# Attention stage: folding all key-tile pairs by accumulating DMA, with new semaphore accounting for the denominator sums

A Trainium2 kernel in raw Bass, reviewed for correctness before it was run.

## The reference

~~~python
import numpy as np
import jax
import jax.numpy as jnp
def _softmax(x, axis=-1):
    return jax.nn.softmax(x, axis=axis)
def _gelu(x):
    return jax.nn.gelu(x, approximate=True)
def _silu(x):
    return jax.nn.silu(x)
def _sigmoid(x):
    return jax.nn.sigmoid(x)
def _layernorm(x, axis=-1, eps=1e-05):
    m = jnp.mean(x, axis=axis, keepdims=True)
    v = jnp.var(x, axis=axis, keepdims=True)
    return (x - m) / jnp.sqrt(v + eps)
def _scatter_add(tgt, idx, src, axis=0):
    return tgt.at[idx].add(src)
def _segment_sum(src, seg, n):
    return jax.ops.segment_sum(src, seg, n)
kernel_name = 'mk_cond_seq_d1_seqx_r2_8a3083'
def setup_inputs(seed: int=0):
    np.random.seed(seed)
    _w = jnp.asarray
    def _rec_inputs():
        import jax
        import jax.numpy as jnp
        _rk = jax.random.key(seed)
        x = -0.0002928 + 1 * jax.random.normal(jax.random.fold_in(_rk, 1), (2, 2048, 512), jnp.float32)
        _lenS = 2048 - jax.random.randint(jax.random.fold_in(_rk, 7), (2,), 0, max(1, 2048 // 4) + 1, jnp.int32)
        _lenS2 = 2048 - jax.random.randint(jax.random.fold_in(_rk, 8), (2,), 0, max(1, 2048 // 4) + 1, jnp.int32)
        cond_1024 = 0.000887014 + 1.03683 * jax.random.normal(jax.random.fold_in(_rk, 11), (2, 512), jnp.float32)
        return (x, cond_1024)
    x, cond_1024 = _rec_inputs()
    def _L0_cond_setup():
        import jax, jax.numpy as jnp
        import numpy as np
        EPS = float(np.finfo(np.float32).eps)
        def _rmsnorm(x, g):
            return x * jax.lax.rsqrt(jnp.mean(x * x, axis=-1, keepdims=True) + EPS) * g
        def _silu(x):
            return x * jax.nn.sigmoid(x)
        def _swiglu(x):
            a, gate = jnp.split(x, 2, axis=-1)
            return a * _silu(gate)
        def _rope(x):
            T, hd = (x.shape[1], x.shape[-1])
            inv_freq = 1.0 / 10000.0 ** (jnp.arange(0, hd, 2, dtype=jnp.float32) / hd)
            ang = jnp.arange(T, dtype=jnp.float32)[:, None] * inv_freq[None, :]
            cos = jnp.cos(ang)[None, :, None, :]
            sin = jnp.sin(ang)[None, :, None, :]
            x0, x1 = (x[..., 0::2], x[..., 1::2])
            o0 = x0 * cos - x1 * sin
            o1 = x1 * cos + x0 * sin
            return jnp.stack([o0, o1], axis=-1).reshape(x.shape)
        def _mha(x, w_qkv, b_qkv, w_ao, b_ao, n_head):
            B, T, C = x.shape
            hd = C // n_head
            qkv = x @ w_qkv + b_qkv
            q, k, v = jnp.split(qkv, 3, axis=-1)
            q = _rope(q.reshape(B, T, n_head, hd)).transpose(0, 2, 1, 3)
            k = _rope(k.reshape(B, T, n_head, hd)).transpose(0, 2, 1, 3)
            v = v.reshape(B, T, n_head, hd).transpose(0, 2, 1, 3)
            attn = jnp.einsum('bhqd,bhkd->bhqk', q, k) * (1.0 / np.sqrt(hd))
            attn = jax.nn.softmax(attn, axis=-1)
            out = jnp.einsum('bhqk,bhkd->bhqd', attn, v)
            out = out.transpose(0, 2, 1, 3).reshape(B, T, C)
            return out @ w_ao + b_ao
        def _ffn(x, w_fc, b_fc, w_fo, b_fo):
            return _swiglu(x @ w_fc + b_fc) @ w_fo + b_fo
        key = jax.random.key(seed)
        ks = jax.random.split(key, 10)
        B, T, D, H = (2, 1024, 512, 16)
        s = 0.02
        return {'x': jax.random.normal(ks[0], (B, T, D), jnp.float32), 'time_emb': jax.random.normal(ks[1], (B, D), jnp.float32), 'g1': jnp.ones((D,), jnp.float32), 'g2': jnp.ones((D,), jnp.float32), 'w_qkv': jax.random.normal(ks[2], (D, 3 * D), jnp.float32) * s, 'b_qkv': jnp.zeros((3 * D,), jnp.float32), 'w_ao': jax.random.normal(ks[3], (D, D), jnp.float32) * s, 'b_ao': jnp.zeros((D,), jnp.float32), 'w_fc': jax.random.normal(ks[4], (D, 8 * D), jnp.float32) * s, 'b_fc': jnp.zeros((8 * D,), jnp.float32), 'w_fo': jax.random.normal(ks[5], (4 * D, D), jnp.float32) * s, 'b_fo': jnp.zeros((D,), jnp.float32), 'w_t1': jax.random.normal(ks[6], (D, 2 * D), jnp.float32) * s, 'b_t1': jnp.zeros((2 * D,), jnp.float32), 'w_t2': jax.random.normal(ks[7], (D, 4 * D), jnp.float32) * s, 'b_t2': jnp.zeros((4 * D,), jnp.float32)}
    _L0_cond_all = _L0_cond_setup()
    _L0_cond_in = {k: v for k, v in _L0_cond_all.items() if k in ('g1', 'g2', 'w_qkv', 'b_qkv', 'w_ao', 'b_ao', 'w_fc', 'b_fc', 'w_fo', 'b_fo', 'w_t1', 'b_t1', 'w_t2', 'b_t2')}
    del _L0_cond_all
    return {'x': x, 'cond_1024': cond_1024, 'L0_cond_g1': _L0_cond_in['g1'], 'L0_cond_g2': _L0_cond_in['g2'], 'L0_cond_w_qkv': _L0_cond_in['w_qkv'], 'L0_cond_b_qkv': _L0_cond_in['b_qkv'], 'L0_cond_w_ao': _L0_cond_in['w_ao'], 'L0_cond_b_ao': _L0_cond_in['b_ao'], 'L0_cond_w_fc': _L0_cond_in['w_fc'], 'L0_cond_b_fc': _L0_cond_in['b_fc'], 'L0_cond_w_fo': _L0_cond_in['w_fo'], 'L0_cond_b_fo': _L0_cond_in['b_fo'], 'L0_cond_w_t1': _L0_cond_in['w_t1'], 'L0_cond_b_t1': _L0_cond_in['b_t1'], 'L0_cond_w_t2': _L0_cond_in['w_t2'], 'L0_cond_b_t2': _L0_cond_in['b_t2']}
def reference(x, cond_1024, L0_cond_g1, L0_cond_g2, L0_cond_w_qkv, L0_cond_b_qkv, L0_cond_w_ao, L0_cond_b_ao, L0_cond_w_fc, L0_cond_b_fc, L0_cond_w_fo, L0_cond_b_fo, L0_cond_w_t1, L0_cond_b_t1, L0_cond_w_t2, L0_cond_b_t2):
    import jax
    import jax.numpy as jnp
    def _L0_cond_ref(x, time_emb, g1, g2, w_qkv, b_qkv, w_ao, b_ao, w_fc, b_fc, w_fo, b_fo, w_t1, b_t1, w_t2, b_t2):
        import jax, jax.numpy as jnp
        import numpy as np
        EPS = float(np.finfo(np.float32).eps)
        def _rmsnorm(x, g):
            return x * jax.lax.rsqrt(jnp.mean(x * x, axis=-1, keepdims=True) + EPS) * g
        def _silu(x):
            return x * jax.nn.sigmoid(x)
        def _swiglu(x):
            a, gate = jnp.split(x, 2, axis=-1)
            return a * _silu(gate)
        def _rope(x):
            T, hd = (x.shape[1], x.shape[-1])
            inv_freq = 1.0 / 10000.0 ** (jnp.arange(0, hd, 2, dtype=jnp.float32) / hd)
            ang = jnp.arange(T, dtype=jnp.float32)[:, None] * inv_freq[None, :]
            cos = jnp.cos(ang)[None, :, None, :]
            sin = jnp.sin(ang)[None, :, None, :]
            x0, x1 = (x[..., 0::2], x[..., 1::2])
            o0 = x0 * cos - x1 * sin
            o1 = x1 * cos + x0 * sin
            return jnp.stack([o0, o1], axis=-1).reshape(x.shape)
        def _mha(x, w_qkv, b_qkv, w_ao, b_ao, n_head):
            B, T, C = x.shape
            hd = C // n_head
            qkv = x @ w_qkv + b_qkv
            q, k, v = jnp.split(qkv, 3, axis=-1)
            q = _rope(q.reshape(B, T, n_head, hd)).transpose(0, 2, 1, 3)
            k = _rope(k.reshape(B, T, n_head, hd)).transpose(0, 2, 1, 3)
            v = v.reshape(B, T, n_head, hd).transpose(0, 2, 1, 3)
            attn = jnp.einsum('bhqd,bhkd->bhqk', q, k) * (1.0 / np.sqrt(hd))
            attn = jax.nn.softmax(attn, axis=-1)
            out = jnp.einsum('bhqk,bhkd->bhqd', attn, v)
            out = out.transpose(0, 2, 1, 3).reshape(B, T, C)
            return out @ w_ao + b_ao
        def _ffn(x, w_fc, b_fc, w_fo, b_fo):
            return _swiglu(x @ w_fc + b_fc) @ w_fo + b_fo
        n_head = 16
        tp = _swiglu(time_emb @ w_t1 + b_t1) @ w_t2 + b_t2
        shift1, scale1, shift2, scale2 = jnp.split(tp, 4, axis=-1)
        h = _rmsnorm(x, g1) * (1.0 + scale1[:, None, :]) + shift1[:, None, :]
        x = x + _mha(h, w_qkv, b_qkv, w_ao, b_ao, n_head)
        h = _rmsnorm(x, g2) * (1.0 + scale2[:, None, :]) + shift2[:, None, :]
        x = x + _ffn(h, w_fc, b_fc, w_fo, b_fo)
        return x
    x = _L0_cond_ref(x, cond_1024, L0_cond_g1, L0_cond_g2, L0_cond_w_qkv, L0_cond_b_qkv, L0_cond_w_ao, L0_cond_b_ao, L0_cond_w_fc, L0_cond_b_fc, L0_cond_w_fo, L0_cond_b_fo, L0_cond_w_t1, L0_cond_b_t1, L0_cond_w_t2, L0_cond_b_t2)
    return x
_drawn_inputs = setup_inputs
def setup_inputs(seed=0):
    import zlib
    import numpy as np
    out = dict(_drawn_inputs(seed))
    spreads = {'L0_cond_g1': (1.0, 0.6),
     'L0_cond_g2': (1.0, 0.559),
     'L0_cond_b_qkv': (0.0, 0.1),
     'L0_cond_b_ao': (0.0, 0.8),
     'L0_cond_b_fc': (0.0, 0.8),
     'L0_cond_b_fo': (0.0, 0.8),
     'L0_cond_b_t1': (0.0, 0.8),
     'L0_cond_b_t2': (0.0, 0.284)}
    factors = {'cond_1024': 3.461, 'L0_cond_w_t1': 3.496, 'L0_cond_w_t2': 3.227}
    for name, (base, spread) in spreads.items():
        noise = np.random.default_rng([zlib.crc32(name.encode()), seed]).standard_normal(out[name].shape)
        drawn = base * np.exp(spread * noise) if base else spread * noise
        out[name] = jnp.asarray(drawn.astype(out[name].dtype))
    for name, factor in factors.items():
        out[name] = (out[name] * factor).astype(out[name].dtype)
    return out
~~~

## The kernel before

This version passed the check below.

Parts that the change does not touch are left out, as marked.

~~~python
from contextlib import ExitStack
import concourse.bass as bass
from concourse import mybir
F32 = mybir.dt.float32
F32R = mybir.dt.float32r
ALU = mybir.AluOpType
ACT = mybir.ActivationFunctionType
AX = mybir.AxisListType
NB, T, D, H = 2, 2048, 512, 16
HD = D // H
F = 4 * D
P = 128
KT = D // P
TB = 512
SUB = TB // P
NJ = T // TB
GH = P // HD
NG = NB * H // GH
NK = T // P
UNITS = NG * NJ
EPS = 1.1920928955078125e-07
SCALE = 1.0 / HD ** 0.5
C_BT1, C_BT2, C_G1, C_G2, C_BQK, C_COND, C_BFC = 0, 8, 24, 28, 32, 40, 48
C_ALL = C_BFC + 2 * F // P
A1, B1, A2, B2 = range(4)
def f32(ap):
    return ap.bitcast(F32)
class Memory:
    def __init__(self, nc, stack, stage):
        self.nc, self.stack, self.stage = nc, stack, stage
    def sb(self, name, shape, dt=F32):
        return self.stack.enter_context(self.nc.sbuf_tensor(f"{self.stage}_{name}", shape, dt))
    def ps(self, name, banks):
        return self.stack.enter_context(self.nc.psum_tensor(f"{self.stage}_{name}", [P, banks, 512], F32))
    def sem(self, name):
        return self.stack.enter_context(self.nc.semaphore(f"{self.stage}_{name}"))
def rms_newton(dve, ms, r, y, e, sqrt_done, n, own, base, rstd_ready):
# ... lines 38 to 43 left out
    dve.wait_ge(own, base + 3)
    dve.tensor_scalar(e[:], e[:], -0.5, 1.5, ALU.mult, ALU.add).then_inc(own, 1)
    dve.wait_ge(own, base + 4)
    dve.tensor_tensor(y[:], y[:], e[:], ALU.mult).then_inc(rstd_ready, 1)
def stage_p(nc, io, keep):
    with ExitStack() as stack:
# ... lines 50 to 119 left out
        def _(dve):
# ... lines 121 to 137 left out
            dve.tensor_tensor(hb[:], ps[:, 1, 0:2 * KT * NB].rearrange("p (n b) -> p n b", b=NB),
                              chan[:, C_BT1:C_BT1 + 8].unsqueeze(2).broadcast_to([P, 8, NB]), ALU.add).then_inc(hb_ready, 1)
            dve.wait_ge(gate_ready, 1)
            dve.tensor_tensor(zt[:], hb[:, 0:KT, :], gate[:], ALU.mult).then_inc(zt_ready, 1)
            dve.wait_ge(t2_done, 1)
            link(dve.tensor_tensor(tp[:], ps[:, 0, 256:256 + 4 * KT * NB].rearrange("p (n b) -> p n b", b=NB),
                                   chan[:, C_BT2:C_BT2 + 16].unsqueeze(2).broadcast_to([P, 16, NB]), ALU.add))
            for b in range(NB):
                for shift, a, g in ((0, A1, C_G1), (2 * KT, A2, C_G2)):
                    link(dve.tensor_scalar(cond_ab[:, b, a, :], tp[:, shift + KT:shift + 2 * KT, b], 1.0, None, ALU.add))
                    link(dve.tensor_tensor(cond_ab[:, b, a, :], cond_ab[:, b, a, :], chan[:, g:g + KT], ALU.mult))
                    link(dve.tensor_copy(cond_ab[:, b, a + 1, :], tp[:, shift:shift + KT, b]))
def stage_a(nc, io, keep, scratch):
    with ExitStack() as stack:
# ... lines 152 to 174 left out
        NT = 2 * KT
# ... lines 176 to 185 left out
        def _(sp):
# ... lines 187 to 192 left out
            def body(it, s, more):
                blk = 2 * it + s
                for t in range(NT):
# ... lines 196 to 199 left out
                    sp.dma_start(scratch["qk_lo"][t // KT, s * KT + t % KT, :, bass.ds(it * TB, TB)], f32(q_lo[:, t % 2, :])).then_inc(stored[t % 2], 16)
                if more and not (isinstance(it, int) and s == 0):
                    sp.wait_ge(xn_done, SUB * (blk + 2))
                    sp.dma_start(x[:], xv[s, it + 1]).then_inc(x_in, 16)
# ... lines 204 to 211 left out
        def _(act):
            act.sem_inc(q_ready, 4)
            act.sem_inc(hhi_done, 2)
            def squares(n):
                act.wait_ge(x_in, 16 * (n + 1))
                if not (isinstance(n, int) and n == 0):
                    act.wait_ge(xT_done, KT * n)
                for i in range(SUB):
# ... lines 220 to 280 left out
        def _(dve):
# ... lines 282 to 286 left out
            dve.sem_inc(v_ready, 2)
            def means(n):
                dve.wait_ge(ss_done, n + 1)
                dve.tensor_scalar(ms[:], ss[:], 1.0 / D, EPS, ALU.mult, ALU.add).then_inc(ms_ready, 1)
            def rstd(n):
                rms_newton(dve, ms, root, y, e, sqrt_done, n + 1, own, 4 * n, rstd_ready)
            def modulate(n, s, lo=0, hi=KT + 1):
                for c in range(lo, hi):
                    item = KT * n + c
                    if c < KT:
                        dve.wait_ge(xT_done, item + 1)
                        dve.wait_ge(hhi_done, item + 1)
                        dve.wait_ge(h_ready, item + 1)
                        dve.tensor_scalar(hf[:, c % 2, :], ps_t[:, c % 2, :], cond_ab[:, s, A1, c:c + 1],
                                          cond_ab[:, s, B1, c:c + 1], ALU.mult, ALU.add).then_inc(hf_ready, 1)
                    if c:
                        dve.wait_ge(hhi_done, item + 2)
                        dve.tensor_tensor(h_lo[s][:, c - 1, :], hf[:, (c - 1) % 2, :], f32(h_hi[s][:, c - 1, :]),
                                          ALU.subtract).then_inc(h_ready, 1)
            means(0)
            rstd(0)
            modulate(0, 0)
            swap = [i ^ 1 for i in range(32)]
            def body(it, s, more):
                blk = 2 * it + s
                def split_lo(t):
                    tile = NT * blk + t
                    dve.wait_ge(hi_ready, tile + 1)
                    dve.tensor_tensor(q_lo[:, t % 2, :], qc[:, t % 2, :], f32(q_hi[:, t % 2, :]), ALU.subtract).then_inc(lo_ready, 1)
                for t in range(NT):
                    tile = NT * blk + t
                    dve.wait_ge(qp_ready, tile + 1)
                    dve.wait_ge(q_ready, tile + 1 + 4)
                    dve.nop(nofuse=True)
                    dve.stream_shuffle(rot[:, t % 2, :], q[:, t % 2, :], swap).then_inc(shuf_done, 1)
                    if t:
                        split_lo(t - 1)
                    dve.wait_ge(shuf_done, tile + 1 + 2)
                    dve.tensor_tensor(rot[:, t % 2, :], rot[:, t % 2, :], sin[:, bass.ds(it * TB, TB)], ALU.mult).then_inc(rs_ready, 1)
                    if more:
                        if t == 2:
                            means(blk + 1)
                        if t == 3:
                            rstd(blk + 1)
                    dve.wait_ge(rs_ready, tile + 1)
                    dve.wait_ge(qc_ready, tile + 1 + 2)
                    dve.tensor_tensor(qc[:, t % 2, :], qc[:, t % 2, :], rot[:, t % 2, :], ALU.add).then_inc(qp_ready, 1)
                split_lo(NT - 1)
                if more:
                    modulate(blk + 1, 1 - s, 0, 2)
                for i in range(SUB):
                    if i == 2 and more:
                        modulate(blk + 1, 1 - s, 2)
                    dve.wait_ge(v_ps, SUB * blk + i + 1 + 4)
                    dve.wait_ge(v_stored[i % 2], 16 * (SUB // 2 * blk + i // 2 + 1))
                    dve.tensor_tensor(vsb[:, i % 2, :], ps_v[:, i % 2, :], bv[:], ALU.add).then_inc(v_ready, 1)
            run(dve, body)
        @block.tensor
        def _(pe):
            pe.sem_inc(v_ps, 4)
            def transposes(n, lo, hi, first=False):
                pe.wait_ge(xn_done, SUB * (n + 1))
                for c in range(lo, hi):
                    if not (first and c < 2):
                        pe.wait_ge(hf_ready, KT * n + c + 1)
                    for i in range(SUB):
                        last = pe.transpose(ps_t[:, c % 2, i * P:(i + 1) * P], xn[:, i, c * P:(c + 1) * P], ident[:])
                    last.then_inc(xT_done, 1)
            transposes(0, 0, KT, first=True)
            def body(it, s, more):
                blk = 2 * it + s
                pe.wait_ge(h_ready, KT * (blk + 1) + 2)
                for t in range(NT):
                    pe.wait_ge(q_ready, NT * blk + t + 1)
                    n = 0
                    for k in range(KT):
                        for w, h in ((w_hi, h_hi), (w_hi, h_lo), (w_lo, h_hi)):
                            last = pe.matmul(ps_qk[:, t % 4, :], w[:, k, t * P:(t + 1) * P], h[s][:, k, :],
                                             start=n == 0, stop=n == 3 * KT - 1)
                            n += 1
                    last.then_inc(qk_ps, 1)
                if more:
                    transposes(blk + 1, 0, 2)
                for i in range(SUB):
                    if i == 2 and more:
                        transposes(blk + 1, 2, KT)
                    pe.wait_ge(v_ready, SUB * blk + i + 1)
                    n = 0
                    for k in range(KT):
                        for w, h in ((w_hi, h_hi), (w_lo, h_hi), (w_hi, h_lo)):
                            last = pe.matmul(ps_v[:, i % 2, :], h[s][:, k, i * P:(i + 1) * P], w[:, k, 2 * D:3 * D],
                                             start=n == 0, stop=n == 3 * KT - 1)
                            n += 1
                    last.then_inc(v_ps, 1)
            run(pe, body)
PAIRS = NK // 2 - 1
ADDS = PAIRS + 1
RING = 8
LEAD = 2
EARLY = 4
def stage_b(nc, io, keep, scratch):
    with ExitStack() as stack:
        m = Memory(nc, stack, "b")
        ident, ones = keep["ident"], keep["ones"]
        KR, QR = 3 * HD, 3 * HD + 2
        ks = [m.sb(f"ks{i}", [QR, GH, T], F32R) for i in range(2)]
        qs = [m.sb(f"qs{i}", [QR, GH, TB], F32R) for i in range(4)]
        vg = [m.sb(f"vg{i}", [P, NK, P]) for i in range(2)]
        pt = m.sb("pt", [P, RING, GH, TB])
        acc = [m.sb(f"acc{i}", [P, GH, TB]) for i in range(2)]
        one_rows = pt[0:2, 0:T // TB].rearrange("p r h n -> p (r h n)")
        mpart = [m.sb(f"mpart{i}", [P, GH * SUB, 4]) for i in range(2)]
        mneg = m.sb("mneg", [P, GH * SUB])
        m_hi = m.sb("m_hi", [GH * SUB, P], F32R)
        m_lo = m.sb("m_lo", [GH * SUB, P], F32R)
        o_sb, d_sb = (m.sb(n, [P, TB]) for n in ("o_sb", "d_sb"))
        dcol = m.sb("dcol", [P, GH * TB // P])
        ps_s, ps_m, ps_o, ps_d = m.ps("s", LEAD), m.ps("m", EARLY), m.ps("o", 1), m.ps("d", 1)
        k_in, v_in, m_in = ([m.sem(f"{n}{i}") for i in range(2)] for n in ("k_in", "v_in", "m_in"))
        q_in = [m.sem(f"q_in{i}") for i in range(4)]
        pair_in = [m.sem(f"pair_in{i}") for i in range(2)]
        names = ("ones_in", "st_done", "p_ready", "pv_done", "max_ps", "max_done", "mneg_ready", "mT_ps", "mhi_ready",
                 "mlo_ready", "o_init", "o_read", "d_ps", "d_read", "recip", "o_stored", "pool_added", "ones_ready",
                 "m_out", "d_out", "dcol_in", "r_out")
        (ones_in, st_done, p_ready, pv_done, max_ps, max_done, mneg_ready, mT_ps, mhi_ready,
         mlo_ready, o_init, o_read, d_ps, d_read, recip, o_stored, pool_added, ones_ready,
         m_out, d_out, dcol_in, r_out) = (m.sem(n) for n in names)
        ITEMS = GH * SUB * 4
        ORDER, TURN = "smsmmsms", 10
        PER = ITEMS // NK
        AHEAD = PER * (NK - TURN)
        assert ORDER.count("m") == PER and ORDER.count("s") == GH
        D_AT = 7
        def added(u, n):
            return ADDS * u + ADDS + (n + 3 if n < PAIRS - 1 else 2 + ADDS)
        STEPS = GH * NK
        assert ITEMS == STEPS
        qk_hi = scratch["qk_hi"].rearrange("k g (h d) n -> k g d h n", h=GH)
        qk_lo = scratch["qk_lo"].rearrange("k g (h d) n -> k g d h n", h=GH)
        block = stack.enter_context(nc.Block())
        def run(eng, body):
            with eng.Fori(0, UNITS // 8) as pair:
                for j in range(8):
                    body(8 * pair + j, pair, j)
        @block.sync
        def _(sp):
            sp.sem_inc(o_stored, 16)
            sp.sem_inc(d_out, 16)
            sp.sem_inc(r_out, 16 * GH)
            def load_keys(G, i, r, half):
                src = qk_hi if r != 1 else qk_lo
                heads = slice(GH // 2 * half, GH // 2 * (half + 1))
                sp.dma_start(f32(ks[i][r * HD:(r + 1) * HD, heads, :]), src[1, G][:, heads, :]).then_inc(k_in[i], 16)
            def load_values(G, i, half):
                part = slice(NK // 2 * half, NK // 2 * (half + 1))
                sp.dma_start(vg[i][:, part, :], scratch["v"][G][:, part, :]).then_inc(v_in[i], 16)
            def load_piece(j, G, i, step):
                piece = 3 * (j % 4) + step
                if piece < 6:
                    load_keys(G, i, piece // 2, piece % 2)
                elif piece < 8:
                    load_values(G, i, piece % 2)
            def load_queries(G, c, i):
                for r, src in enumerate((qk_hi, qk_hi, qk_lo)):
                    sp.dma_start(f32(qs[i][r * HD:(r + 1) * HD, :, :]), src[0, G, :, :, c * TB:(c + 1) * TB]).then_inc(q_in[i], 16)
            def load_maxima(n, i, qslot):
                for row, (src, ready, credit) in enumerate(((m_hi, mhi_ready, 0), (m_lo, mlo_ready, 1))):
                    sp.wait_ge(ready, n + 1 + credit)
                    sp.dma_start(scratch["m"][i, row].rearrange("(r p) -> r p", p=P), f32(src[:])).then_inc(m_out, 16)
                sp.wait_ge(m_out, 32 * (n + 1))
                sp.dma_start(f32(qs[qslot][KR:QR, :, :]).rearrange("r h n -> r (h n)"), scratch["m"][i]).then_inc(m_in[i], 16)
            def store_output(n, G, c):
                sp.wait_ge(o_read, n + 1)
                sp.dma_start(scratch["o"][G, :, c * TB:(c + 1) * TB], o_sb[:]).then_inc(o_stored, 16)
            def spread_denominators(n):
                sp.wait_ge(d_read, n + 2)
                sp.dma_start(scratch["d"], d_sb[0:P:HD, :]).then_inc(d_out, 16)
                sp.wait_ge(d_out, 16 * (n + 2))
                sp.wait_ge(r_out, 16 * GH * (n + 1))
                sp.dma_start(dcol[:], scratch["d"].rearrange("h (r c) -> (h r) c", r=HD)).then_inc(dcol_in, 16)
            def store_reciprocals(n, G, c):
                sp.wait_ge(recip, n + 1)
                dst = scratch["r"][G, :, c * TB:(c + 1) * TB].rearrange("h (r c) -> h r c", r=HD)
                for h in range(GH):
                    sp.dma_start(dst[h], dcol[h * HD:(h + 1) * HD, :]).then_inc(r_out, 16)
            load_queries(0, 0, 0)
            for half in range(2):
                for r in range(3):
                    load_keys(0, 0, r, half)
            for half in range(2):
                load_values(0, 0, half)
            sp.wait_ge(ones_ready, 1)
            for i in range(2):
                sp.dma_start(f32(ks[i][KR:QR, :, :]).rearrange("r h n -> r (h n)"), one_rows).then_inc(ones_in, 16)
            load_queries(0, 1, 1)
            load_maxima(0, 0, 0)
            def body(u, pair, j):
                sp.wait_ge(st_done, STEPS * (u + 1))
                load_queries((2 * pair + (j + 2) // 4) % NG, (j + 2) % 4, (j + 2) % 4)
                nG, ni = (2 * pair + j // 4 + 1) % NG, (j // 4 + 1) % 2
                G, c = (2 * pair + (j + 7) // 4 + NG - 2) % NG, (j + 3) % 4
                store_output(u, G, c)
                sp.wait_ge(pv_done, NK * u + RING - 1 + 3)
                load_piece(j, nG, ni, 0)
                sp.wait_ge(pv_done, NK * u + RING - 1 + 6)
                load_piece(j, nG, ni, 1)
                spread_denominators(u)
                load_maxima(u + 1, (j + 1) % 2, (j + 1) % 4)
                load_piece(j, nG, ni, 2)
                store_reciprocals(u, G, c)
            run(sp, body)
            store_output(UNITS, NG - 1, NJ - 1)
            spread_denominators(UNITS)
            store_reciprocals(UNITS, NG - 1, NJ - 1)
            sp.wait_ge(o_stored, 16 * (UNITS + 2))
            sp.wait_ge(r_out, 16 * GH * (UNITS + 2))
            sp.wait_ge(m_in[0], 16 * (UNITS // 2 + 1))
            for i in range(2):
                sp.wait_ge(q_in[i], 48 * (UNITS // 4 + 1))
            sp.wait_ge(k_in[0], 96 * (NG // 2 + 1))
            sp.wait_ge(v_in[0], 32 * (NG // 2 + 1))
        @block.scalar
        def _(act):
            act.sem_inc(p_ready, STEPS)
            act.sem_inc(d_read, 1)
            def read_products(u):
                act.wait_ge(pv_done, NK * u + RING - 1)
                act.wait_ge(o_stored, 16 * (u + 1))
                act.activation(o_sb[:], ps_o[:, 0, :], ACT.Copy).then_inc(o_read, 1)
            def read_denominators(u):
                act.wait_ge(d_ps, u + 1 + 1)
                act.wait_ge(d_out, 16 * (u + 1))
                act.activation(d_sb[:], ps_d[:, 0, :], ACT.Copy).then_inc(d_read, 1)
            def slot_free(u, kt, pair, j):
                act.wait_ge(pv_done, NK * u + kt + 1)
                old = (kt - RING) % NK
                if old >= 2 and old % 2 == 0:
                    g = PAIRS * (j if kt >= RING else j - 1) + old // 2 - 1
                    if g >= 0:
                        act.wait_ge(pair_in[g % 2], 16 * (PAIRS * 4 * pair + g // 2 + 1 + g % 2))
                    else:
                        act.wait_ge(pool_added, added(u - 1, old // 2 - 1))
                elif old >= 2:
                    act.wait_ge(pool_added, added(u if kt >= RING else u - 1, old // 2 - 1))
                else:
                    act.wait_ge(pool_added, ADDS * u + ADDS + 1)
            act.wait_ge(ones_ready, 3)
            act.wait_ge(o_init, 1)
            def body(u, pair, j):
                for kt in range(NK):
                    slot_free(u, kt, pair, j)
                    for h in range(GH):
                        i = GH * kt + h
                        act.wait_ge(st_done, STEPS * (u + 1) + i + 1)
                        act.activation(pt[:, kt % RING, h, :], ps_s[:, i % LEAD, :], ACT.Exp,
                                       scale=SCALE).then_inc(p_ready, 1)
                        if kt == 0 and h == LEAD - 1:
                            read_products(u)
                    if kt == D_AT + 1:
                        read_denominators(u)
            run(act, body)
            read_products(UNITS)
            read_denominators(UNITS)
        @block.gpsimd
        def _(pool):
            pool.memset(one_rows, 1.0).then_inc(ones_ready, 1)
            pool.memset(acc[1][:], 1.0).then_inc(ones_ready, 1)
            pool.wait_ge(ones_in, 32)
            pool.memset(pt[:, RING - 2:RING, :, :], 1.0).then_inc(ones_ready, 1)
            pool.wait_ge(ones_ready, 3)
            pool.dma_start(pt[:, RING - 1, :, :], pt[:, RING - 2, :, :], accum_op=ALU.add).then_inc(pair_in[1], 16)
            pool.sem_inc(pool_added, ADDS)
            def first_pair(u, slot):
                pool.wait_ge(p_ready, STEPS * (u + 1) + GH * 2)
                pool.wait_ge(d_ps, u + 1)
                pool.tensor_tensor(acc[slot][:], pt[:, 0, :, :], pt[:, 1, :, :], ALU.add).then_inc(pool_added, 1)
            def fold_pair(u, j, pair, n):
                kt = 2 * n + 3
                pool.wait_ge(pv_done, NK * u + RING - 1 + kt + 1)
                pool.nop(nofuse=True)
                pool.dma_start(pt[:, kt % RING, :, :], pt[:, (kt - 1) % RING, :, :], accum_op=ALU.add).then_inc(pair_in[(PAIRS * j + n) % 2], 16)
            def add_pair(u, j, pair, n, slot):
                g = PAIRS * j + n
                pool.wait_ge(pair_in[g % 2], 16 * (PAIRS * 4 * pair + g // 2 + 1 + g % 2))
                pool.wait_ge(pool_added, added(u, n) - 1)
                pool.tensor_tensor(acc[slot][:], acc[slot][:], pt[:, (2 * n + 3) % RING, :, :], ALU.add).then_inc(pool_added, 1)
            def body(u, pair, j):
                first_pair(u, j % 2)
                fold_pair(u, j, pair, 0)
                add_pair(u - 1, j - 1, pair, PAIRS - 1, (j + 1) % 2)
                for n in range(1, PAIRS):
                    fold_pair(u, j, pair, n)
                    add_pair(u, j, pair, n - 1, j % 2)
            run(pool, body)
            pool.sem_inc(pool_added, 1)
            add_pair(UNITS - 1, 7, UNITS // 8 - 1, PAIRS - 1, 1)
        @block.vector
        def _(dve):
            dve.sem_inc(max_done, ITEMS)
            dve.sem_inc(mlo_ready, 1)
            def maxima(n, slot, lo, hi):
                for i in range(lo, hi):
                    dve.wait_ge(max_ps, ITEMS * n + i + 1)
                    dve.tensor_reduce(mpart[slot][:, i // 4, i % 4:i % 4 + 1], ps_m[:, i % EARLY, :], AX.X, ALU.max).then_inc(max_done, 1)
            def finish_max(n, slot):
                dve.wait_ge(max_done, ITEMS * (n + 2))
                dve.tensor_reduce(mneg[:], mpart[slot][:], AX.X, ALU.max, negate=True).then_inc(mneg_ready, 1)
            def split_max(n):
                dve.wait_ge(mT_ps, n + 1)
                dve.tensor_copy(m_hi[:], ps_d[0:GH * SUB, 0, 0:P]).then_inc(mhi_ready, 1)
                dve.wait_ge(mhi_ready, n + 1)
                dve.tensor_tensor(m_lo[:], ps_d[0:GH * SUB, 0, 0:P], f32(m_hi[:]), ALU.subtract).then_inc(mlo_ready, 1)
            def invert(u):
                dve.wait_ge(dcol_in, 16 * (u + 1))
                dve.reciprocal(dcol[:], dcol[:]).then_inc(recip, 1)
            maxima(0, 0, 0, ITEMS)
            finish_max(0, 0)
            maxima(1, 1, 0, PER)
            split_max(0)
            maxima(1, 1, PER, AHEAD)
            def body(u, pair, j):
                at = AHEAD
                for kt in range(NK):
                    if kt == TURN:
                        finish_max(u + 1, (j + 1) % 2)
                        at = 0
                    ahead = 1 if kt < TURN else 2
                    maxima(u + ahead, (j + ahead) % 2, at, at + PER)
                    at += PER
                    if kt == TURN + 1:
                        split_max(u + 1)
                    if kt == NK - 2:
                        invert(u)
            run(dve, body)
            invert(UNITS)
        @block.tensor
        def _(pe):
            pe.sem_inc(pv_done, RING - 1)
            pe.sem_inc(d_ps, 1)
            pe.sem_inc(st_done, STEPS)
            def maxima(n, kslot, qslot, lo, hi):
                for i in range(lo, hi):
                    h, s, k = i // 16, i // 4 % 4, i % 4
                    pe.wait_ge(max_done, ITEMS * (n + 1) + i + 1 - EARLY)
                    pe.matmul(ps_m[:, i % EARLY, :], qs[qslot][0:KR, h, s * P:(s + 1) * P],
                              ks[kslot][0:KR, h, k * TB:(k + 1) * TB], start=True, stop=True).then_inc(max_ps, 1)
            def denominators(u, slot):
                pe.wait_ge(pool_added, added(u - 1, PAIRS - 1))
                pe.wait_ge(mlo_ready, u + 2)
                pe.wait_ge(d_read, u + 1)
                for h in range(GH):
                    last = pe.matmul(ps_d[h * HD:(h + 1) * HD, 0, :], ones[:, 0:HD], acc[slot][:, h, :], start=True, stop=True)
                last.then_inc(d_ps, 1)
            def operands(j, pair):
                pe.wait_ge(q_in[j % 4], 48 * (2 * pair + j // 4 + 1))
                pe.wait_ge(k_in[j // 4 % 2], 96 * (pair + j // 8 + 1))
            def turn_max(n):
                pe.wait_ge(mneg_ready, n + 1)
                pe.transpose(ps_d[0:GH * SUB, 0, 0:P], mneg[:], ident[:]).then_inc(mT_ps, 1)
            def scores(n, kslot, qslot, i):
                kt, h = i // GH, i % GH
                pe.wait_ge(p_ready, STEPS * (n + 1) + i + 1 - LEAD)
                pe.matmul(ps_s[:, i % LEAD, :], ks[kslot][0:QR, h, kt * P:(kt + 1) * P], qs[qslot][0:QR, h, :],
                          start=True, stop=True).then_inc(st_done, 1)
            for i in range(SUB):
                last = pe.matmul(ps_o[:, 0, i * P:(i + 1) * P], ones[:], ones[:], start=True, stop=True)
            last.then_inc(o_init, 1)
            operands(0, 0)
            maxima(0, 0, 0, 0, ITEMS)
            operands(1, 0)
            maxima(1, 0, 1, 0, PER)
            turn_max(0)
            maxima(1, 0, 1, PER, AHEAD)
            pe.wait_ge(ones_ready, 3)
            pe.wait_ge(ones_in, 32)
            pe.wait_ge(m_in[0], 16)
            for h in range(LEAD):
                scores(0, 0, 0, h)
            def body(u, pair, j):
                kslot, qslot = j // 4 % 2, j % 4
                nj = j + 1
                nk, nq = nj // 4 % 2, nj % 4
                at = AHEAD
                for kt in range(NK):
                    i = GH * kt + LEAD
                    if kt == TURN:
                        operands(j + 2, pair)
                        at = 0
                    for what in ORDER:
                        if what == "s":
                            if i == STEPS:
                                pe.wait_ge(m_in[nj % 2], 16 * (4 * pair + nj // 2 + 1))
                            if i < STEPS:
                                scores(u, kslot, qslot, i)
                            else:
                                scores(u + 1, nk, nq, i - STEPS)
                            i += 1
                        else:
                            if kt < TURN:
                                maxima(u + 1, nk, nq, at, at + 1)
                            else:
                                maxima(u + 2, (j + 2) // 4 % 2, (j + 2) % 4, at, at + 1)
                            at += 1
# ... lines 690 to 692 left out
                    if kt == 0:
                        pe.wait_ge(o_read, u + 1)
                        if j % 4 == 0:
                            pe.wait_ge(v_in[kslot], 32 * (pair + 1))
                    pe.wait_ge(p_ready, STEPS * (u + 1) + GH * (kt + 1))
                    for h in range(GH):
                        last = pe.matmul(ps_o[h * HD:(h + 1) * HD, 0, :], vg[kslot][:, kt, h * HD:(h + 1) * HD],
                                         pt[:, kt % RING, h, :], start=kt == 0, stop=kt == NK - 1)
                    last.then_inc(pv_done, 1)
                    if kt == D_AT:
                        denominators(u, (j + 1) % 2)
            run(pe, body)
            denominators(UNITS, 1)
def stage_c(nc, io, keep, scratch):
    with ExitStack() as stack:
# ... lines 708 to 765 left out
        def _(pool):
# ... lines 767 to 777 left out
            def add_bias(it, s):
                pool.wait_ge(x_in[s], 16 * (it + 1))
                for i in range(SUB):
                    pool.tensor_tensor(x[s][:, i, :], x[s][:, i, :], bao[:], ALU.add).then_inc(xb_ready, 1)
            def body(it, s, more):
                blk = 2 * it + s
                pool.wait_ge(x2_ready, SUB * (blk + 1) + 2 * SUB)
                pool.wait_ge(y0_stored, 16 * (blk + 1))
                for i in range(SUB):
                    pool.tensor_tensor(y0[:, i, :], x2[:, i, :], bfo[:], ALU.add).then_inc(y0_ready, 1)
                if more:
                    normalise(it + 1, s)
# ... lines 790 to 847 left out
        def _(dve):
# ... lines 849 to 854 left out
            def residual(it, s):
                blk = 2 * it + s
                dve.wait_ge(xb_ready, SUB * (blk + 1))
                for i in range(SUB):
                    dve.wait_ge(ps_done, SUB * blk + i + 1 + 2 * SUB)
                    if i == 0:
                        dve.wait_ge(xn_done, SUB * (blk + 1))
                        dve.wait_ge(y0_ready, SUB * (blk + 1))
                    dve.tensor_tensor(x2[:, i, :], ps_y[:, i, :], x[s][:, i, :], ALU.add).then_inc(x2_ready, 1)
            def body(it, s, more):
                blk = 2 * it + s
                dve.wait_ge(ss_done, blk + 1)
                dve.tensor_scalar(ms[:], ss[:], 1.0 / D, EPS, ALU.mult, ALU.add).then_inc(ms_ready, 1)
                rms_newton(dve, ms, root, y, e, sqrt_done, blk + 1, own, 4 * blk, rstd_ready)
                if more:
                    residual(it + s, 1 - s)
                for c in range(KT + 1):
                    item = KT * blk + c
                    if c < KT:
# ... lines 874 to 876 left out
                        dve.tensor_scalar(hf[:, c % 2, :], ps_t[:, c, :], cond_ab[:, s, A2, c:c + 1],
                                          cond_ab[:, s, B2, c:c + 1], ALU.mult, ALU.add).then_inc(hf_ready, 1)
                    if c:
                        dve.wait_ge(hhi_done, item + 2)
# ... lines 881 to 921 left out
def stage_d(nc, io, keep, scratch, out, half):
    with ExitStack() as stack:
        m = Memory(nc, stack, f"d{half}")
        NF = F // P // 2
# ... lines 926 to 939 left out
        src = scratch[f"y{half}"].rearrange("b (j s p) c -> b j p s c", j=NJ, s=SUB)
        dst = (out if half else scratch["y1"]).rearrange("b (j s p) c -> b j p s c", j=NJ, s=SUB)
        chan = keep["chan"]
        GATE, VALUE = 1, 0
# ... lines 944 to 990 left out
        def _(act):
# ... lines 992 to 997 left out
            def body(it, s, split):
                for f in range(NF):
# ... lines 1000 to 1006 left out
                    act.activation(u_hi[:, f % 2, :], uf[:, f % 2, :], ACT.Copy).then_inc(uhi_ready, 1)
                    if split and f + 2 < NF:
                        split(f + 2)
            run(act, body, split)
        @block.vector
        def _(dve):
# ... lines 1013 to 1019 left out
            def body(it, s, split):
                blk = 2 * it + s
                for f in range(NF):
# ... lines 1023 to 1028 left out
                    dve.scalar_tensor_tensor(uf[:, f % 2, :], ps_a[:, f % 2, :], chan[:, t:t + 1], sg[:, f % 2, :],
                                             ALU.add, ALU.mult).then_inc(uf_ready, 1)
                    dve.wait_ge(uhi_ready, n + 1 + 2)
                    dve.tensor_tensor(u_lo[:, f % 2, :], uf[:, f % 2, :], f32(u_hi[:, f % 2, :]), ALU.subtract).then_inc(ulo_ready, 1)
                    if split and f + 2 < NF:
                        split(f + 2)
                dve.wait_ge(y_in[s], 16 * (it + 1))
                dve.wait_ge(fo_done, NF * (blk + 1) + 2)
                for i in range(SUB):
                    dve.tensor_tensor(y[s][:, i, :], y[s][:, i, :], ps_y[:, i, :], ALU.add).then_inc(y_done, 1)
            run(dve, body, split)
        @block.tensor
        def _(pe):
# ... lines 1042 to 1056 left out
            def project(it, s, f):
# ... lines 1058 to 1061 left out
                for i in range(SUB):
                    for n, (u, w) in enumerate(((u_hi, w2_hi), (u_hi, w2_lo), (u_lo, w2_hi))):
                        last = pe.matmul(ps_y[:, i, :], u[:, f % 2, i * P:(i + 1) * P], w[:, f, :],
                                         start=f == 0 and n == 0, stop=f == NF - 1 and n == 2)
                last.then_inc(fo_done, 1)
            def body(it, s, more):
                for f in range(NF):
                    if f < NF - 1:
                        hidden(it, s, f + 1)
                    elif more:
                        hidden(it + s, 1 - s, 0)
                    project(it, s, f)
# ... lines 1074 to 1079 left out
def build(nc, io, out):
    scratch = {}
    for name, shape in (("qk_hi", (2, NG, P, T)), ("qk_lo", (2, NG, P, T)), ("v", (NG, P, NK, P)), ("o", (NG, P, T)),
                        ("h_hi", (NG, P, T)), ("h_lo", (NG, P, T)), ("y0", (NB, T, D)),
                        ("y1", (NB, T, D)), ("m", (2, 2, GH * TB)), ("d", (GH, TB)), ("r", (NG, GH, T))):
        scratch[name] = nc.dram_tensor(f"scratch_{name}", shape, F32, kind="Internal").ap()
# ... lines 1086 to 1103 left out
_INS = {"x": "x", "cond": "cond_1024"} | {
    n: f"L0_cond_{n}" for n in ("g1", "g2", "w_qkv", "b_qkv", "w_ao", "b_ao", "w_fc", "b_fc", "w_fo", "b_fo",
                                "w_t1", "b_t1", "w_t2", "b_t2")}
def _rotary_tables():
# ... lines 1108 to 1113 left out
    return (np.ascontiguousarray(np.tile(cos, (GH, 1)).astype(np.float32)),
            np.ascontiguousarray(np.tile(sin, (GH, 1)).astype(np.float32)))
def kernel(**inputs):
# ... lines 1117 to 1124 left out
    for name, a in arrays.items():
        io[name[3:]] = nc.dram_tensor(name, a.shape, mybir.dt.from_np(a.dtype), kind="ExternalInput").ap()
    io["b_v"] = io["b_qkv"][2 * D:3 * D]
    out = nc.dram_tensor("out", (NB, T, D), F32, kind="ExternalOutput").ap()
    build(nc, io, out)
    r = run_bass_kernel_spmd(nc, [arrays], core_ids=[0])
    return r.results[0]["out"]
~~~

## The change

The softmax denominators of a unit are sums over 16 exponentiated key tiles. Previously the Pool engine added tiles 0 and 1 directly, and accumulating DMAs folded the other seven pairs. Now all eight pairs are folded by DMA, so Pool makes seven adds per unit instead of eight, the first combining folded pairs 0 and 1 straight into `acc`. With an even number of pairs per unit, the parity of `pair_in` follows `n` alone, and one helper, `landed(u, n)`, replaces the running pair index.

~~~diff
--- before.py
+++ after.py
@@ -378,10 +378,10 @@
                                              start=n == 0, stop=n == 3 * KT - 1)
                             n += 1
                     last.then_inc(v_ps, 1)
             run(pe, body)
-PAIRS = NK // 2 - 1
-ADDS = PAIRS + 1
+PAIRS = NK // 2
+ADDS = PAIRS - 1
 RING = 8
 LEAD = 2
 EARLY = 4
 def stage_b(nc, io, keep, scratch):
@@ -417,9 +417,11 @@
         AHEAD = PER * (NK - TURN)
         assert ORDER.count("m") == PER and ORDER.count("s") == GH
         D_AT = 7
         def added(u, n):
-            return ADDS * u + ADDS + (n + 3 if n < PAIRS - 1 else 2 + ADDS)
+            return ADDS * u + ADDS + (n + 1 if n < PAIRS - 1 else 1 + ADDS)
+        def landed(u, n):
+            return 16 * (PAIRS // 2 * u + n // 2 + 1 + n % 2)
         STEPS = GH * NK
         assert ITEMS == STEPS
         qk_hi = scratch["qk_hi"].rearrange("k g (h d) n -> k g d h n", h=GH)
         qk_lo = scratch["qk_lo"].rearrange("k g (h d) n -> k g d h n", h=GH)
@@ -519,18 +521,13 @@
                 act.activation(d_sb[:], ps_d[:, 0, :], ACT.Copy).then_inc(d_read, 1)
             def slot_free(u, kt, pair, j):
                 act.wait_ge(pv_done, NK * u + kt + 1)
                 old = (kt - RING) % NK
-                if old >= 2 and old % 2 == 0:
-                    g = PAIRS * (j if kt >= RING else j - 1) + old // 2 - 1
-                    if g >= 0:
-                        act.wait_ge(pair_in[g % 2], 16 * (PAIRS * 4 * pair + g // 2 + 1 + g % 2))
-                    else:
-                        act.wait_ge(pool_added, added(u - 1, old // 2 - 1))
-                elif old >= 2:
-                    act.wait_ge(pool_added, added(u if kt >= RING else u - 1, old // 2 - 1))
+                v = u if kt >= RING else u - 1
+                if old % 2 == 0 and (kt >= RING or j):
+                    act.wait_ge(pair_in[old // 2 % 2], landed(v, old // 2))
                 else:
-                    act.wait_ge(pool_added, ADDS * u + ADDS + 1)
+                    act.wait_ge(pool_added, added(v, max(old // 2, 1)))
             act.wait_ge(ones_ready, 3)
             act.wait_ge(o_init, 1)
             def body(u, pair, j):
                 for kt in range(NK):
@@ -555,32 +552,32 @@
             pool.memset(pt[:, RING - 2:RING, :, :], 1.0).then_inc(ones_ready, 1)
             pool.wait_ge(ones_ready, 3)
             pool.dma_start(pt[:, RING - 1, :, :], pt[:, RING - 2, :, :], accum_op=ALU.add).then_inc(pair_in[1], 16)
             pool.sem_inc(pool_added, ADDS)
-            def first_pair(u, slot):
-                pool.wait_ge(p_ready, STEPS * (u + 1) + GH * 2)
-                pool.wait_ge(d_ps, u + 1)
-                pool.tensor_tensor(acc[slot][:], pt[:, 0, :, :], pt[:, 1, :, :], ALU.add).then_inc(pool_added, 1)
-            def fold_pair(u, j, pair, n):
-                kt = 2 * n + 3
+            def fold_pair(u, n):
+                kt = 2 * n + 1
                 pool.wait_ge(pv_done, NK * u + RING - 1 + kt + 1)
                 pool.nop(nofuse=True)
-                pool.dma_start(pt[:, kt % RING, :, :], pt[:, (kt - 1) % RING, :, :], accum_op=ALU.add).then_inc(pair_in[(PAIRS * j + n) % 2], 16)
-            def add_pair(u, j, pair, n, slot):
-                g = PAIRS * j + n
-                pool.wait_ge(pair_in[g % 2], 16 * (PAIRS * 4 * pair + g // 2 + 1 + g % 2))
-                pool.wait_ge(pool_added, added(u, n) - 1)
-                pool.tensor_tensor(acc[slot][:], acc[slot][:], pt[:, (2 * n + 3) % RING, :, :], ALU.add).then_inc(pool_added, 1)
+                pool.dma_start(pt[:, kt % RING, :, :], pt[:, (kt - 1) % RING, :, :], accum_op=ALU.add).then_inc(pair_in[n % 2], 16)
+            def add_pair(u, n, slot):
+                pool.wait_ge(pair_in[n % 2], landed(u, n))
+                if n == 1:
+                    pool.wait_ge(pair_in[0], landed(u, 0))
+                    pool.wait_ge(d_ps, u + 1)
+                    first = pt[:, 1, :, :]
+                else:
+                    pool.wait_ge(pool_added, added(u, n) - 1)
+                    first = acc[slot][:]
+                pool.tensor_tensor(acc[slot][:], first, pt[:, (2 * n + 1) % RING, :, :], ALU.add).then_inc(pool_added, 1)
             def body(u, pair, j):
-                first_pair(u, j % 2)
-                fold_pair(u, j, pair, 0)
-                add_pair(u - 1, j - 1, pair, PAIRS - 1, (j + 1) % 2)
-                for n in range(1, PAIRS):
-                    fold_pair(u, j, pair, n)
-                    add_pair(u, j, pair, n - 1, j % 2)
+                fold_pair(u, 0)
+                add_pair(u - 1, PAIRS - 1, (j + 1) % 2)
+                fold_pair(u, 1)
+                for n in range(2, PAIRS):
+                    fold_pair(u, n)
+                    add_pair(u, n - 1, j % 2)
             run(pool, body)
-            pool.sem_inc(pool_added, 1)
-            add_pair(UNITS - 1, 7, UNITS // 8 - 1, PAIRS - 1, 1)
+            add_pair(UNITS - 1, PAIRS - 1, 1)
         @block.vector
         def _(dve):
             dve.sem_inc(max_done, ITEMS)
             dve.sem_inc(mlo_ready, 1)
~~~

## The check

The check is the build for the chip, then a run in the instruction-level simulator with its race detector on. The run must end, and the outputs must be finite and agree with the reference within bounds. The ways it can end:

A. it passes
B. a data race: two accesses to the same memory (SBUF, PSUM or DRAM) that nothing orders, a PSUM bank conflict among them
C. a semaphore race: a wait that different increments can meet, or an increment or clear that is not ordered with a wait and can change what the wait sees
D. deadlock or hang: instructions wait on each other for ever, whether the build finds the cycle, the simulator stops, or the run times out
E. NaN or inf turns up in an output or on the way
F. wrong values: finite, but they differ from the reference by more than the check allows
G. a read of memory that was never written or still holds another tile's data, or an access out of bounds
H. the build refuses the kernel: no space, an operand or instruction that the hardware rules do not allow, or a check of the builder such as low-precision accumulation
I. the chip stops the program with an error

## The review, before the run

Constants: NK = 16, RING = 8, PAIRS = 8, ADDS = 7, UNITS = 32.

**Counts of `pool_added`.** The start value is 7. Body u makes `add_pair(u - 1, 7)` and then adds 1 to 6 of u. The first brings the count to 7u+8, and add n brings it to 7u+8+n. `added` gives 7u+8 for (u-1, 7) and 7u+8+n for (u, n), so they agree. After the loop the count is 231. The last add waits for 231 and makes 232, which `denominators(UNITS, 1)` needs. Dropping `sem_inc(pool_added, 1)` is right.

**Counts of `pair_in`.** There are four folds per parity per unit, plus the initial DMA on `pair_in[1]`. `landed` gives 16(4u+n/2+1) for even n and one more 16 for odd n. At u = 0, `landed(-1, 7)` is 16, which the initial DMA meets. The totals are right.

**`acc` reuse.** Add 1 overwrites the slot of unit u-2 after `pool.wait_ge(d_ps, u + 1)`. That value follows the PE's read of that slot. Later adds wait for the preceding add. Safe.

**`pt` ring reuse.** A fold waits for the PV matmul of its odd tile, so both tiles have been read. Odd slots are released by `added(v, max(old // 2, 1))`, which for tiles 1 and 3 is add 1, their reader. Even slots are released by `landed`, or for j = 0 by the later add. The counts name the right events.

**Progress.** ACT at kt = 9 needs add 1, which needs fold 2, which needs PV of tile 5. ACT at kt = 5 of the next unit needs add 6, behind PV of tile 15. ACT at kt = 7 needs `add_pair(u - 1, 7)`, behind fold 0 and PV of tile 1. `denominators` at kt = 7 needs the same add. No cycle.

**Uninitialised reads and numerics.** `pt[6:8]` and `acc[1]` are still filled before the dummy unit -1. The sums stay fp32. Shapes match.

**DMAs in flight per semaphore.** This deserves the least trust. The old order was fold g, then add g-1, with parity taken from the running index. Fold g+1 therefore always followed a wait for fold g-1, its predecessor on the same semaphore. The new Pool order is fold 0, add (u-1, 7), fold 1, fold 2, add 1, fold 3, add 2, and so on.

- `pair_in[1]`: fold 1 follows the wait for the previous fold 7; fold 3 follows add 1; folds 5 and 7 follow adds 3 and 5. Safe.
- `pair_in[0]`: fold 0 follows add 6 of the previous unit; folds 4 and 6 follow adds 2 and 4. Safe.
- `pair_in[0]`, folds 0 and 2: fold 2 is issued before add 1, and add 1 holds Pool's first wait for fold 0, `pool.wait_ge(pair_in[0], landed(u, 0))`.

Another path could still order fold 2 after fold 0. Fold 2 waits only for `pv_done` of tile 5. That needs exponentials 0 to 5, whose `slot_free` waits concern unit u-1 (old = 8 to 13). ACT's first wait for fold 0 is at kt = 8. The PE never waits on `pair_in`. `add_pair(u - 1, 7)` waits on `pair_in[1]`. No path exists.

So two DMAs, each adding 16 to `pair_in[0]`, can be open together. The wait for 16(4u+1) can be met by a mixture of their increments. The Trainium skill's page "DMA: Bandwidth & Descriptors" warns of this: engines finish independently, and two in-flight DMAs on one semaphore can fill each other's count. ACT at kt = 8 could then overwrite `pt[:, 0]` while fold 0 reads it.

In simulated time fold 0 probably lands first, since about four key tiles separate the two issues. The values may therefore come out right, but a detector working from ordering would object in the first unit. It could instead report the data race that follows.

Chances: A 0.14, B 0.10, C 0.70, D 0.02, E 0.005, F 0.015, G 0.01, H 0.005, I 0.005.

Forecast: C

## The result

The version failed with a semaphore race.

~~~text
SemaphoreRace: Activation (I-37918) waits for semaphore $154 b_pair_in0 >= 16, which can be met by Pool (I-12115) (incremented it to 16) and also by Pool (I-12154) (incremented it to 32): on hardware the wait may pass after either.
~~~

## The repair

A later version passed the same check. Against the failing version:

~~~diff
--- before.py
+++ after.py
@@ -555,29 +555,29 @@
             pool.sem_inc(pool_added, ADDS)
             def fold_pair(u, n):
                 kt = 2 * n + 1
                 pool.wait_ge(pv_done, NK * u + RING - 1 + kt + 1)
                 pool.nop(nofuse=True)
                 pool.dma_start(pt[:, kt % RING, :, :], pt[:, (kt - 1) % RING, :, :], accum_op=ALU.add).then_inc(pair_in[n % 2], 16)
             def add_pair(u, n, slot):
                 pool.wait_ge(pair_in[n % 2], landed(u, n))
                 if n == 1:
-                    pool.wait_ge(pair_in[0], landed(u, 0))
                     pool.wait_ge(d_ps, u + 1)
                     first = pt[:, 1, :, :]
                 else:
                     pool.wait_ge(pool_added, added(u, n) - 1)
                     first = acc[slot][:]
                 pool.tensor_tensor(acc[slot][:], first, pt[:, (2 * n + 1) % RING, :, :], ALU.add).then_inc(pool_added, 1)
             def body(u, pair, j):
                 fold_pair(u, 0)
                 add_pair(u - 1, PAIRS - 1, (j + 1) % 2)
                 fold_pair(u, 1)
+                pool.wait_ge(pair_in[0], landed(u, 0))
                 for n in range(2, PAIRS):
                     fold_pair(u, n)
                     add_pair(u, n - 1, j % 2)
             run(pool, body)
             add_pair(UNITS - 1, PAIRS - 1, 1)
         @block.vector
         def _(dve):
             dve.sem_inc(max_done, ITEMS)
             dve.sem_inc(mlo_ready, 1)
~~~

## Which parts matter

Each of these was run through the same check:

- only the part of the repair at lines 564 to 564 (from `pool.wait_ge(pair_in[0], landed(u, 0))`) of the failing version: failed with a semaphore race, as before
- only the part of the repair at lines 575 to 575 (from `for n in range(2, PAIRS):`) of the failing version: passed the check

## Why

**The fault.** `fold_pair` issues an accumulating DMA and attaches `.then_inc(pair_in[n % 2], 16)`. Folds 0 and 2 of a unit therefore share `pair_in[0]`. In the failing body Pool runs `fold_pair(u, 0)`, `add_pair(u - 1, PAIRS - 1, (j + 1) % 2)`, `fold_pair(u, 1)`, and then the loop begins with `fold_pair(u, 2)`. Pool's first wait for fold 0 is `pool.wait_ge(pair_in[0], landed(u, 0))`, inside `add_pair(u, 1, ...)`. That call comes after fold 2 has been issued. The add in between, for pair 7 of the unit before, waits on `pair_in[1]`.

No other engine supplies the order in the lines printed. Fold 2 waits for `pv_done` of tile 5, which rests on the exponentials of tiles 0 to 5. The `slot_free` waits of those tiles concern old tiles 8 to 13 of the unit before.

**The message.** For u = 0, `landed(0, 0)` is 16·(0 + 0 + 1 + 0) = 16. On Activation, kt = 8 gives `old` = 0, so `slot_free` takes the first branch and waits for `pair_in[0] >= 16`. It is Activation's only wait on that semaphore for 16: at kt 0 to 7 the first unit (j = 0) uses `pool_added`, and kt = 12 waits for 32. The two increments named, to 16 and to 32, match folds 0 and 2 of the first unit. Both can be open at once, so either can supply counts towards 16. Every unit repeats the pattern at 64u + 16 and 64u + 32.

**How the change brought it in.** The old order was fold g, then add g-1, with a wait for pair g-1 in that add. Fold g+1, which shares a semaphore with fold g-1, always came after that wait. The new code has one add for pairs 0 and 1, so no add, and no wait for fold 0, stands between folds 1 and 2.

**The repair.** The line that cures it is `pool.wait_ge(pair_in[0], landed(u, 0))`, placed after `fold_pair(u, 1)` and before the loop. Pool now issues fold 2 only when fold 0 has delivered its full 16. Folds 4 and 6 already follow adds 2 and 4, and the next unit's fold 0 follows add 6. So `pair_in[0]` has at most one DMA open at any time. The wait is on the DMA's full completion count, so this is a real ordering and not a silenced check. The insertion alone passed.

Removing the same wait from `add_pair` alone failed with a semaphore race, as before. With the insertion in place that wait is redundant, since Pool has already met it; deleting it is tidying.

**Not settled.** The evidence does not say why the report names Activation's wait. No run shows whether the failing version's values would have been right. A separate semaphore for each open fold should also work (not run).

## On a chip

Harm on a chip is possible: the Trainium skill's "DMA: Bandwidth & Descriptors" says that for a DMA issued from GpSimd each of the 16 DMA engines posts its own +1, and reports stale data on trn2 when two DMAs in flight shared one semaphore. Here, by the code, an early pass would let Activation overwrite `pt[:, 0, :, :]` while fold 0 reads it, and the denominators could be wrong. How often that would happen, with fold 2 waiting for the PV matmul of tile 5, nothing shown tells.

## The review in hindsight

The review was right. The deciding step was to write out Pool's new issue order and ask, for each semaphore, whether a wait for the previous DMA stands before the next one: "fold 2 is issued before add 1, and add 1 holds Pool's first wait for fold 0". It then closed the other routes by taking fold 2's `pv_done` wait back through the exponentials to `slot_free`, and it foresaw a report in the first unit.

It found the totals of `pair_in` right and did not stop there. Correct totals say nothing about which increment meets a wait. It also named Activation's kt = 8 wait, the one in the report.

One right statement reached past the print: "The PE never waits on `pair_in`" was stated flatly, while three lines of the PE body are left out. The printed lines support it, and the result agrees.

## What to carry to other kernels

When a change merges or moves waits around DMAs that rotate over a few semaphores, write out the issue order and check, wherever a wait takes less than the total of the DMAs open on its semaphore, that the previous DMA on that semaphore has been waited for in full before the next is issued. Matching totals do not show this. A wait for the first DMA's count alone that stands after the second issue comes too late to keep the two apart, even if it stands before the use of the data. Check the start of each period apart from its steady state: here the loop's later folds were ordered and only folds 0 and 2 were not.
